# A change to a kernel

A Trainium2 kernel in Tile. Each change is traced through the code before it is run; then its result is given, and at the end why.

## The inputs

The reference program's inputs, by name, type and shape:

~~~text
x: float32 [64, 32, 256]
ctx_512: float32 [64, 257, 64]
L0_xattn_Wq: float32 [256, 256]
L0_xattn_Wkv_expand: float32 [512, 64]
L0_xattn_Wout: float32 [256, 256]
L0_attn_g_norm: float32 [256]
L0_attn_Wq: float32 [256, 2048]
L0_attn_Wkv: float32 [256, 256]
L0_attn_Wout: float32 [2048, 256]
L0_attn_g_out: float32 [256]
L0_ffn_Wr: float32 [16, 256]
L0_ffn_br: float32 [16]
L0_ffn_W1: float32 [1024, 256]
L0_ffn_W2: float32 [256, 1024]
L1_xattn_Wq: float32 [2048, 256]
L1_xattn_w_kc_q: float32 [16, 128, 192]
L1_xattn_w_kc_kv: float32 [16, 128, 64]
L1_xattn_W_qr: float32 [16, 192, 64]
L1_xattn_W_kr: float32 [16, 64, 64]
L1_xattn_Wo: float32 [256, 2048]
L1_attn_Wq: float32 [16, 256, 16]
L1_attn_bq: float32 [16, 16]
L1_attn_Wk: float32 [4, 256, 16]
L1_attn_bk: float32 [4, 16]
L1_attn_Wv: float32 [4, 256, 16]
L1_attn_bv: float32 [4, 16]
L1_ffn_router_w: float32 [256, 8]
L1_ffn_gate_w: float32 [8, 256, 512]
L1_ffn_up_w: float32 [8, 256, 512]
L1_ffn_down_w: float32 [8, 512, 256]
~~~

## The kernel

This version passes the check below. Parts that the changes do not touch are left out, as marked.

~~~python
from contextlib import ExitStack
import concourse.bass as bass
import concourse.tile as tile
from concourse import mybir
from concourse._compat import with_exitstack
F32 = mybir.dt.float32
AF = mybir.ActivationFunctionType
ALU = mybir.AluOpType
AX = mybir.AxisListType
PSUM = bass.MemoryType.PSUM
P = 128
B, S, D = 64, 32, 256
NT = B * S // P
NG = NT // 4
KC = D // P
NKV, DC = 257, 64
NH = 16
NE = 8
NS = NT + NE - 1
NR = NE * B * S + NE * P
DP = D + 4
FE = 3072
# ... lines 23 to 29 left out
def bc(ap, axis, n):
    shape = list(ap.shape)
    shape.insert(axis, n)
    return ap.unsqueeze(axis).to_broadcast(shape)
@with_exitstack
def perceiver_kernel(ctx: ExitStack, tc: tile.TileContext, a: dict, out: bass.AP):
    nc = tc.nc
    const = ctx.enter_context(tc.tile_pool(name="const", bufs=1))
    xtp = ctx.enter_context(tc.tile_pool(name="xtp", bufs=2))
    xnp = ctx.enter_context(tc.tile_pool(name="xnp", bufs=4))
    small = ctx.enter_context(tc.tile_pool(name="small", bufs=4))
    dram = ctx.enter_context(tc.tile_pool(name="dram", bufs=1, space=bass.MemoryType.DRAM))
    wc = ExitStack()
    wab = ExitStack()
    wd = ExitStack()
    wcp = wc.enter_context(tc.tile_pool(name="wcp", bufs=1, side="right"))
    wabp = wab.enter_context(tc.tile_pool(name="wabp", bufs=1, side="right"))
    wa = ExitStack()
    wap = wa.enter_context(tc.tile_pool(name="wap", bufs=1, side="right"))
    def weight(pool, name, shape):
        return pool.tile(shape, F32, name=name)
    def sm(name, shape):
        return small.tile(shape, F32, tag=name.split("_")[0], name=name)
    cst = const.tile([P, C_N], F32, name="cst")
    xf = [const.tile([P, DP], F32, tag=f"x{t}", name=f"x{t}") for t in range(NT)]
    xs = [x[:, :D] for x in xf]
    for t in range(4):
        nc.sync.dma_start(xs[t], a["x"][t * P : (t + 1) * P, :])
# ... lines 58 to 75 left out
        src_ = a["ctxa"].rearrange("d (t c) -> d t c", c=P)[:, 4 * g : 4 * g + 4, :]
        nc.sync.dma_start(ctxa[0:DC, 4 * g : 4 * g + 4, :], src_)
        nc.sync.dma_start(ctxa[DC:P, 4 * g : 4 * g + 4, 0:64], src_[:, :, 64:P])
    load_ctxa(0)
    a_o = weight(wap, "a_o", [P, KC, D])
# ... lines 81 to 90 stand in the diff
    m8 = cst[:, C_M8 : C_M8 + 8]
    m4 = cst[:, C_M4 : C_M4 + 4]
    caus = cst[:, C_CAUS : C_CAUS + S]
    desc = cst[:, C_DESC : C_DESC + 16]
    pad = const.tile([P, DP], F32, name="pad")
    def write_pad(n_):
        nc.vector.memset(pad, 0.0)
        nc.vector.memset(pad[:, D : D + 1], 2.0 * B * S)
        r0 = n_ * NE * P
        nc.sync.dma_start(
            srt[r0 : r0 + NE * P].rearrange("(j p) c -> p j c", p=P), bc(pad, 1, NE)
        )
    srt = dram.tile([NR, DP], F32, name="srt")
# ... lines 104 to 111 left out
    def rstd_of(mv, n, name, power=False):
        if power:
            rs = sm(f"lnr_{name}", [P, n])
            nc.gpsimd.tensor_scalar(rs, mv[:, :, 1], EPS, None, ALU.add)
            nc.gpsimd.tensor_tensor(rs, rs, mhalf[:, 0:n], ALU.pow)
            return rs
        ve = sm(f"lnv_{name}", [P, n])
        nc.vector.tensor_scalar_add(ve, mv[:, :, 1], EPS)
        sd = sm(f"lns_{name}", [P, n])
        nc.scalar.activation(sd, ve, AF.Sqrt)
        rs = sm(f"lnr_{name}", [P, n])
        nc.vector.reciprocal(rs, sd)
        return rs
    def stats(mv_slot, src, name):
        st = sm(f"lnb_{name}", [P, 6])
        nc.vector.bn_stats(st, src)
        nc.vector.bn_aggr(mv_slot, st)
    def ln_scale(mv, name, twice=False, power=False):
        rs = rstd_of(mv, 4, name, power)
        if twice:
            v2 = sm(f"lnw_{name}", [P, 4, 2])
            nc.vector.tensor_tensor(v2[:, :, 1], mv[:, :, 1], rs, ALU.mult)
            nc.vector.tensor_tensor(v2[:, :, 1], v2[:, :, 1], rs, ALU.mult)
            rs2 = rstd_of(v2, 4, f"{name}b", power)
            nc.vector.tensor_tensor(rs2, rs2, rs, ALU.mult)
            rs = rs2
        sh = sm(f"lnh_{name}", [P, 4])
        nc.vector.scalar_tensor_tensor(sh, mv[:, :, 0], -1.0, rs, ALU.mult, ALU.mult)
        return rs, sh
    def ln_out(x_, rs, sh, i, name, act=False):
        y = xnp.tile([P, D], F32, tag="xn", name=f"xn_{name}_{i}")
# ... lines 143 to 156 left out
    def ln_group(g, name, twice=False, act=False, power=False):
        mv = sm(f"lnm_{name}{g}", [P, 4, 2])
# ... lines 159 to 162 left out
    def norm(g, part, name, mvs, lat):
# ... lines 164 to 171 left out
        else:
            if part == 2:
                mv, rs = mvs[g]
# ... lines 175 to 180 left out
    def transposed(xn, ps, g, name, gain=None):
        xT = xtp.tile([P, KC, 512], F32, tag="xT", name=f"xT_{name}{g}")
        for k in range(KC):
            tp = ps.tile([P, 512], F32, tag="mm", name=f"tp_{name}{g}_{k}")
# ... lines 185 to 193 left out
    def transposed_part(xn, xT, ps, k, name):
        tp = ps.tile([P, 512], F32, tag="mm", name=f"tp_{name}_{k}")
# ... lines 196 to 212 left out
    def heads_on_partitions(s, ps, t, work, name):
        pt = ps.tile([P, 512], F32, tag="PT", name=f"ptp_{name}{t}")
        sf = s.rearrange("p h k -> p (h k)")
        for c in range(4):
            nc.tensor.transpose(pt[:, c * P : (c + 1) * P], sf[:, c * P : (c + 1) * P], ident)
        pT = work.tile([P, 4, P], F32, tag="pT", name=f"pT_{name}{t}")
        nc.scalar.copy(pT.rearrange("p c q -> p (c q)"), pt)
        return pT
# ... lines 221 to 251 left out
    mbp = mbw.enter_context(tc.tile_pool(name="mbp", bufs=8))
# ... lines 253 to 259 left out
        xT = latT[g]
# ... lines 261 to 264 left out
            kv_ps = ps.tile([P, D], F32, tag="mm", name=f"kvp{g}_{i}")
# ... lines 266 to 286 left out
        kT_ps = ps.tile([P, 512], F32, tag="mm", name=f"kTp{g}")
# ... lines 288 to 292 left out
    with tc.tile_pool(name="wA", bufs=2) as work, tc.tile_pool(
        name="psA", bufs=1, space=PSUM
    ) as ps1, tc.tile_pool(
        name="psA2", bufs=2, space=PSUM
    ) as ps2, tc.manual_schedule(engines={mybir.EngineType.PE}):
# ... lines 298 to 305 left out
        feats, sc, vals, turned, ctxo = {}, {}, {}, {}, {}
        def group(g, part):
# ... lines 308 to 313 left out
            if part == 0:
                feats[g][2] = transposed(lat.pop(g), ps2, g, "a")
            qT, kd, xT = feats[g]
            for o in range(KC):
                osl = slice(o * P, (o + 1) * P)
                if part == 1:
                    q_ps = ps2.tile([P, 512], F32, tag="mm", name=f"qa{g}_{o}")
# ... lines 321 to 324 left out
                    nc.scalar.copy(qT[:, o, :], q_ps)
                if part == 2:
                    k_ps = ps2.tile([P, 512], F32, tag="mm", name=f"ka{g}_{o}")
# ... lines 328 to 341 left out
        def score(t):
            g, i = divmod(t, 4)
            qT, kd, _ = feats[g]
            s_ps = ps1.tile([P, 4, 512], F32, tag="S", name=f"S_a{t}")
            scores(s_ps, qT, kd, i)
            sc[t] = softmax_rows(s_ps, t, work, "a")
        def power(t):
            nc.scalar.activation(sc[t], sc[t], AF.Exp)
        def share(t):
            s = sc[t]
            su = sm(f"su_a{t}", [P, NH])
            nc.vector.tensor_reduce(su, s, AX.X, ALU.add)
# ... lines 354 to 359 stand in the diff
            for jj in range(2):
                for z in range(2):
                    zs = slice(64 * z, 64 * z + 64)
                    for r in range(4):
                        nc.tensor.matmul(
                            v_ps[z][32 * r : 32 * r + 32, jj * D : (jj + 1) * D],
                            ctxa[zs, t, jj * S : (jj + 1) * S],
                            a_kv[zs, D : 2 * D],
                            start=True,
                            stop=True,
                            tile_position=(64 * z, 32 * r),
                        )
            for z in range(2):
                for jj in range(2):
                    nc.vector.tensor_tensor(
                        vd[:, 2 * z + jj],
                        v_ps[z][:, jj * D : (jj + 1) * D].rearrange(
                            "p (c h d) -> p c h d", c=4, h=4
                        ),
                        bc(bc(m4, 2, 16), 1, 4),
                        ALU.mult,
                    )
        def gather(t):
            pT, vd = turned.pop(t), vals.pop(t)
            o_ps = ps1.tile([P, KC, P], F32, tag="o", name=f"oa{t}")
            for j in range(4):
                for c in range(4):
                    p0 = 64 * (c % 2)
                    nc.tensor.matmul(
                        o_ps[p0 : p0 + 64, c // 2, j * S : (j + 1) * S],
                        vd[:, j, c].rearrange("p h d -> p (h d)"),
                        pT[:, c, j * S : (j + 1) * S],
# ... lines 392 to 395 left out
            nc.scalar.copy(oT, o_ps)
            if 2 <= t < 10:
                z, h4 = divmod(t - 2, 4)
# ... lines 399 to 409 left out
        def project(t):
            oT = ctxo.pop(t)
            y_ps = ps1.tile([P, D], F32, tag="o", name=f"ya{t}")
# ... lines 413 to 417 left out
        warm = ps2.tile([P, 256], F32, tag="mm", name="warm")
        zero = work.tile([P, 256], F32, tag="s", name="zero")
        nc.vector.memset(zero, 0.0)
        for _ in range(18):
# ... lines 422 to 461 left out
    def choose_turn(g, ps, work):
        xn = choice[g]
        xT = choice[g] = work.tile([P, KC, 512], F32, tag="xTr", name=f"xTr{g}", bufs=1)
        for k in range(KC):
            tp = ps.tile([P, 512], F32, tag="mm", name=f"tpr{g}_{k}")
# ... lines 467 to 472 left out
    def choose_blocks(g, ps, work):
        xT = choice[g]
        lg = work.tile([P, 4, 16], F32, tag="lg", name=f"lgc{g}", bufs=1)
        l_ps = ps.tile([P, 4, 16], F32, tag="mm", name=f"lpc{g}")
# ... lines 477 to 490 left out
        su = sm(f"suc_{g}", [P, 4])
# ... lines 492 to 516 left out
        mT_ps = ps.tile([16, 512], F32, tag="mm", name=f"mTp{g}")
# ... lines 518 to 540 left out
    def output(g, hs, i, ps, tag):
        y_ps = ps.tile([P, D], F32, tag=tag, name=f"yc{g}_{i}")
# ... lines 543 to 599 left out
    with tc.tile_pool(name="wB", bufs=2) as work, tc.tile_pool(
        name="psB", bufs=1, space=PSUM
    ) as ps1, tc.tile_pool(name="psB2", bufs=2, space=PSUM) as ps2, tc.manual_schedule(
        engines={
# ... lines 604 to 608 left out
    ):
# ... lines 610 to 640 left out
            q_ps = ps2.tile([P, 2, 256], F32, tag="mm", name=f"qb{pair}_{h2}")
# ... lines 642 to 662 left out
        def similar(t):
# ... lines 664 to 666 left out
            s_ps = ps1.tile([P, 512], F32, tag="S", name=f"Sb{t}")
# ... lines 668 to 688 left out
        def scale(t):
            s_ps, rq = sims[t]
            nc.vector.reciprocal(rq, rq)
            pT = sims[t] = work.tile([P, 512], F32, tag="pT", name=f"pTb{t}")
            nc.vector.tensor_tensor(pT, s_ps, rq, ALU.mult)
        def power(t):
            nc.scalar.activation(sims[t], sims[t], AF.Exp)
        def share(t):
            pT = sims[t]
# ... lines 698 to 702 left out
        def gather(t):
            g, i = divmod(t, 4)
            kv, pT = keys[g][1], sims.pop(t)
            oT = ctxo[t] = work.tile([P, NH, P], F32, tag="oT", name=f"oTb{t}", bufs=1)
            av = [ps1.tile([P, 512], F32, tag="W", name=f"avb{t}_{j}", bufs=4) for j in range(4)]
            for j in range(4):
                jsl = slice(j * S, (j + 1) * S)
                nc.tensor.matmul(av[j], kv[jsl, i, P:], pT[jsl, :], start=True, stop=True)
            for j in range(4):
                jsl = slice(j * S, (j + 1) * S)
                avr = av[j].rearrange("p (h q) -> p h q", h=NH)
                if j % 2 == 0:
                    nc.vector.tensor_copy(oT[:, :, jsl], avr)
                else:
                    nc.scalar.copy(oT[:, :, jsl], avr)
        def project(t):
            oT = ctxo.pop(t)
            y_ps = outs[t] = ps1.tile([P, D], F32, tag="y", name=f"yb{t}")
# ... lines 721 to 724 left out
        def norm_stats(t):
            mv = sm(f"lnm_bo{t}", [P, 1, 2])
# ... lines 727 to 732 left out
        def norm_out(t):
            y_ps, mv, sd = outs.pop(t)
# ... lines 735 to 746 left out
        AHEAD = 10
        fetch(0, work)
        keys_norm(1)
        for n_ in range(AHEAD):
# ... lines 751 to 783 left out
        def spread(g):
            mb = []
            for f in range(8):
                mb.append(mbp.tile([P, 512], F32, tag="mb", name=f"mb{g}_{f}"))
# ... lines 788 to 793 left out
        for f, (slot, place) in enumerate(
            ((13, 2), (13, 3), (14, 0), (14, 1), (14, 2), (14, 3), (15, 0), (15, 1))
        ):
            at(slot, place, lambda f=f: ff_hidden(f))
        for i, (slot, place) in enumerate(((15, 2), (15, 3), (16, 0), (16, 1))):
# ... lines 799 to 801 left out
        for t in range(NT + 1):
            parts = [AHEAD + 4 * t + z for z in range(4)]
# ... lines 804 to 849 left out
    w1 = wd1.enter_context(tc.tile_pool(name="wD1", bufs=1))
    with tc.tile_pool(name="wC", bufs=2) as work, tc.tile_pool(
        name="psC", bufs=2, space=PSUM
    ) as ps2, tc.manual_schedule(
        engines={mybir.EngineType.PE, mybir.EngineType.Activation}
    ):
# ... lines 856 to 975 left out
        xT = xT_c1
# ... lines 977 to 979 left out
        for g in range(1, NG):
            hs = []
            for f in range(8):
                hs.append(work.tile([P, 512], F32, tag="h", name=f"hc{g}_{f}", bufs=9))
                hidden(g, f, xT, mb[f], hs[f], ps2, "h")()
            if g == 1:
                mb = spread(2)
                xn = ln_group(2, "c", power=True)
# ... lines 988 to 990 left out
            if g == 3:
                xn = ln_group(0, "d", power=True)
# ... lines 993 to 998 left out
            for i in range(4):
                output(g, hs, i, ps2, "y")
                if (g, i) == (1, 1):
                    xT = transposed(xn, ps2, 2, "c")
# ... lines 1003 to 1007 left out
                if g == 3 and i == 0:
                    latT[0] = transposed(xn, ps2, 0, "d")
# ... lines 1010 to 1019 left out
    with mbw, wd1:
        wd.close()
        wc.close()
        wep = ctx.enter_context(tc.tile_pool(name="wep", bufs=1, side="right"))
        with tc.tile_pool(name="wD", bufs=2) as work, tc.tile_pool(
            name="psD", bufs=1, space=PSUM
# ... lines 1026 to 1032 stand in the diff
                e_w.tile([P, 4, 4, 4, NH + 1], F32, name=f"vde{z}", bufs=1) for z in range(3)
            ]
            def e_values():
                for vd_ in vd:
                    nc.gpsimd.memset(vd_, 0.0)
# ... lines 1038 to 1040 left out
            def e_bias(t):
                x4 = xs[t].rearrange("p (c h d) -> p c h d", c=4, h=4)
                bv = vec[:, V_BV : V_BV + DC].rearrange("p (c d) -> p c d", c=4)
                nc.gpsimd.tensor_tensor(x4, x4, bc(bv, 2, 4), ALU.add)
# ... lines 1045 to 1048 left out
                    xtp.tile([P, KC, 512], F32, tag="xT", name=f"xT_e{g}"),
                )
            def e_features(g, part, o, ps):
# ... lines 1052 to 1054 left out
                q_ps = ps.tile([P, 512], F32, tag="mm", name=f"qe{g}_{o}_{part}")
# ... lines 1056 to 1076 left out
            NB = B
# ... lines 1078 to 1121 left out
            def score(b):
                ct = rot[b // 4][0]
                qT = queries[b // 8]
                probs[b] = pb = work.tile([P, 2, 2, NKV], F32, tag="pp", name=f"pp{b}", bufs=3)
                for u in range(2):
                    s_ps = ps2.tile([P, 2, 512], F32, tag="S", name=f"Sd{b}_{u}")
                    for hh in range(2):
                        hs = slice(64 * hh, 64 * hh + 64)
# ... lines 1130 to 1138 left out
                    pp = pb[:, u]
# ... lines 1140 to 1158 left out
            def turn(b):
                pT = work.tile([P, 2, 512], F32, tag="pT", name=f"pTd{b}")
                for c in range(2):
                    pt = ps2.tile([P, 512], F32, tag="PT", name=f"pt{b}_{c}")
# ... lines 1163 to 1178 left out
            def gather(b):
                t, j = divmod(b, 4)
                if j == 0:
                    ctxo[t] = work.tile([P, 8, P], F32, tag="co", name=f"co{t}")
                na, (pT, o_ps) = rot[t][1], probsT.pop(b)
                for c in range(2):
                    for hh in range(2):
                        nc.tensor.matmul(
                            o_ps[64 * hh : 64 * hh + 64, 0, :],
                            na[:, j, c, :],
                            pT[:, c, hh * 256 : (hh + 1) * 256],
                            start=(c == 0),
                            stop=(c == 1),
                        )
                nc.vector.tensor_copy(
                    ctxo[t][:, :, j * S : (j + 1) * S],
                    o_ps[:, 0, :].rearrange("p (r q) -> p r q", r=8),
                )
            def project(t):
                co = ctxo.pop(t)
                y_ps = ps1.tile([P, D], F32, tag="mm", name=f"yd{t}")
# ... lines 1200 to 1221 left out
                        latT[g] = xtp.tile([P, KC, 512], F32, tag="xT", name=f"xT_d{g}")
# ... lines 1223 to 1237 left out
            for b in range(NB + 2):
# ... lines 1239 to 1260 left out
                if b == 16:
# ... lines 1262 to 1276 left out
                    for z, v0 in enumerate((V_BQ, V_BK)):
# ... lines 1278 to 1289 left out
    fwp = ctx.enter_context(tc.tile_pool(name="fwp", bufs=1))
    fw = fwp.tile([P, NE * FE], F32, name="fw")
    def load_expert(e, n_):
        key, k_ = (("f_wg", KC), ("f_wu", KC), ("f_wd", 4))[n_]
        c0 = e * FE + n_ * 1024
        nc.vector.memset(fw[:, c0 : c0 + 1], 0.0)
        nc.sync.dma_start(
            fw[:, c0 : c0 + 1024].rearrange("p (k i) -> p k i", k=k_),
            a[key][e].rearrange("(k p) i -> p k i", p=P),
        )
    w1 = ctx.enter_context(tc.tile_pool(name="wF1", bufs=1))
# ... lines 1301 to 1314 left out
    ntile = numbers("ntile", [[1, NS]], 0, NS)
    token = numbers("token", [[P, NT]], 1, NT)
    base = numbers("base", [[B * S, NE]], 0, NE)
    oh = w1.tile([P, NT, NE], F32, name="oh")
    cum = w1.tile([P, NT + 1, NE], F32, name="cum")
    nc.vector.memset(cum[:, 0, :], 0.0)
    done = w1.tile([P, NE], F32, name="done")
    nc.vector.memset(done, 0.0)
# ... lines 1323 to 1359 stand in the diff
        for i in range(n_):
            nc.tensor.transpose(
                tp[:, i * P : (i + 1) * P], xn[i][:, k * P : (k + 1) * P], ident
            )
        nc.scalar.copy(xT[:, k, :], tp)
    def route(ts, ps, tag):
        n_, t0 = len(ts), ts[0]
        xT = rows.pop(ts)[1]
        l_ps = ps.tile([P, n_, NE], F32, tag=tag, name=f"lpf{t0}")
        for i in range(n_):
            for k in range(KC):
                nc.tensor.matmul(
                    l_ps[:, i, :],
                    xT[:, k, i * P : (i + 1) * P],
                    f_r[:, k, :],
                    start=(k == 0),
                    stop=(k == KC - 1),
                )
        rt = sm(f"rtf_{t0}", [P, n_, NE])
        nc.scalar.activation(rt, l_ps, AF.Exp, scale=-1.0)
        nc.vector.tensor_scalar_add(rt, rt, 1.0)
        nc.vector.reciprocal(rt, rt)
        mx = sm(f"mxf_{t0}", [P, n_])
        nc.vector.tensor_reduce(mx, rt, AX.X, ALU.max)
        nc.vector.tensor_tensor(rt, rt, bc(mx, 2, NE), ALU.is_equal)
        nc.vector.tensor_tensor(rt, rt, bc(desc[:, 0:NE], 1, n_), ALU.mult)
        m2 = sm(f"m2f_{t0}", [P, n_])
        nc.vector.tensor_reduce(m2, rt, AX.X, ALU.max)
        nc.vector.tensor_tensor(oh[:, t0 : t0 + n_, :], rt, bc(m2, 2, NE), ALU.is_equal)
        for i, t in enumerate(ts):
            nc.vector.tensor_add(cum[:, t + 1, :], cum[:, t, :], oh[:, t, :])
            nc.gpsimd.tensor_copy(xf[t][:, D + 1 : D + 2], mx[:, i : i + 1])
    def places(ts, ps, tag):
        n_ = len(ts)
        gs = slice(ts[0], ts[0] + n_)
        rank = ps.tile([P, n_ * NE], F32, tag=tag, name=f"rank{ts[0]}")
        nc.tensor.matmul(
            rank, tri, oh[:, gs, :].rearrange("p t e -> p (t e)"), start=True, stop=False
        )
        nc.tensor.matmul(
            rank, one, cum[:, gs, :].rearrange("p t e -> p (t e)"), start=False, stop=True
        )
        sl = sm(f"slr_{ts[0]}", [P, n_, NE])
        nc.vector.tensor_tensor(
            sl, rank.rearrange("p (t e) -> p t e", e=NE), bc(base, 1, n_), ALU.add
        )
        nc.vector.tensor_tensor(sl, sl, oh[:, gs, :], ALU.mult)
        slf = sm(f"slf_{ts[0]}", [P, n_])
        nc.vector.tensor_reduce(slf, sl, AX.X, ALU.add)
        for i, t in enumerate(ts):
            place[t] = slf[:, i : i + 1]
    def send(t):
        nc.vector.tensor_copy(slots[:, t : t + 1], place.pop(t))
        d = nc.gpsimd.indirect_dma_start(
            out=srt,
            out_offset=bass.IndirectOffsetOnAxis(ap=slots[:, t : t + 1], axis=0),
            in_=xf[t],
            in_offset=None,
        ).ins
# ... lines 1419 to 1436 stand in the diff
        L = NE - 1
        te = w1.tile([P, n, L], F32, tag="te", name=f"te{n_tok}")
        nc.vector.tensor_tensor(
            te, bc(ntile[:, 0:n], 2, L), bc(upto[:, 0:L], 1, n), ALU.is_ge
        )
        tef = w1.tile([P, n], F32, tag="tef", name=f"tef{n_tok}")
        nc.vector.tensor_reduce(tef, te, AX.X, ALU.add)
        tei = w1.tile([P, n], I32, name=f"tei{n_tok}")
        nc.vector.tensor_scalar_mul(tef, tef, float(FE))
# ... lines 1446 to 1459 stand in the diff
        rowi = w1.tile([P, n], I32, name=f"rowi{n_tok}")
        nc.vector.tensor_copy(rowi, row)
        if not last:
            nc.vector.tensor_scalar(upto, upto, float(n), 0.0, ALU.subtract, ALU.max)
# ... lines 1464 to 1479 stand in the diff
            if g >= NG or part == 3:
                return []
            if part == 0:
                e_group_start(g)
# ... lines 1484 to 1487 left out
            return [lambda o=o: e_features(g, part, o, ps2) for o in range(KC)]
        def bias(g, part):
            for i in range(2 * part, 2 * part + 2):
                e_bias(4 * g + i)
# ... lines 1492 to 1498 stand in the diff
            nc.scalar.activation(sc[t], sc[t], AF.Exp)
        def values(t):
            g, i = divmod(t, 4)
            v_ps = ps1.tile([P, 4, DC], F32, tag="v", name=f"ve{t}")
            for j in range(4):
                for k in range(KC):
                    for r in range(4):
                        nc.tensor.matmul(
                            v_ps[32 * r : 32 * r + 32, j, :],
                            feats[g][2][:, k, i * P + j * S : i * P + (j + 1) * S],
                            e_v[:, k, :],
                            start=(k == 0),
                            stop=(k == KC - 1),
                        )
            return v_ps
        def place_values(t, v_ps):
            for r in range(4):
                rs = slice(32 * r, 32 * r + 32)
                dst = vd[t % 3][rs].rearrange("p j c h d -> p (j c) h d")[:, :, r, :NH]
                src = v_ps[rs].rearrange("p j (c d) -> p (j c) d", c=4)
                if r == 0:
                    nc.vector.tensor_copy(dst, src)
                else:
                    nc.scalar.copy(dst, src)
        def gather(t):
            pT = turned.pop(t)
            o_ps = ps1.tile([P, NH, NH + 1], F32, tag="o", name=f"oe{t}")
            for c in range(4):
                for j in range(4):
                    nc.tensor.matmul(
                        o_ps[j * S : (j + 1) * S, 4 * c : 4 * c + 4, :],
                        pT[:, c, j * S : (j + 1) * S],
                        vd[t % 3][:, j, c].rearrange("p h d -> p (h d)"),
                        start=True,
                        stop=True,
                    )
            ri = sm(f"ri_e{t}", [P, NH])
            nc.vector.reciprocal(ri, o_ps[:, :, NH])
            on = work.tile([P, D], F32, tag="on", name=f"one{t}", bufs=1)
            nc.vector.tensor_tensor(
# ... lines 1539 to 1558 stand in the diff
        power(0)
# ... lines 1560 to 1750 stand in the diff
    c[:, C_ID : C_ID + P] = np.eye(P)
    c[:, C_BLK : C_BLK + P] = (p[:, None] // S) == (p[None, :] // S)
    c[:, C_M8 : C_M8 + 8] = (p[:, None] // 16) == np.arange(8)
    c[:, C_M4 : C_M4 + 4] = (p[:, None] // S) == np.arange(4)
# ... lines 1755 to 1757 left out
    inv = f(1.0) / np.power(f(10000.0), np.arange(0, DC, 2, dtype=f) / f(DC), dtype=f)
    fr = np.arange(NKV, dtype=f)[:, None] * inv[None, :]
    sin = np.repeat(np.sin(fr), 2, axis=-1)
    cos = np.repeat(np.cos(fr), 2, axis=-1)
# ... lines 1762 to 1773 left out
def kernel(**inputs):
# ... lines 1775 to 1778 left out
    ctx = i["ctx_512"]
# ... lines 1780 to 1787 left out
    vecs[:, V_BK : V_BK + KC] = np.repeat(i["L1_attn_bk"], 4, axis=0).reshape(KC, P).T
    ctxn = np.zeros((B, NKV + 1, DC), dt)
    ctxn[:, :NKV] = ctx
    arrays = {
# ... lines 1792 to 1794 left out
        "x": i["x"].reshape(B * S, D),
        "ctxa": ctx[:, :S, :].transpose(2, 0, 1).reshape(DC, B * S),
        "ctxT": ctx[:, _key_order(np), :].transpose(2, 0, 1),
# ... lines 1798 to 1831 left out
~~~

## The check

Each version is built for the chip and then run in the instruction-level simulator with its race detector on. The run must end, and the outputs must be finite and agree with the reference within bounds. A version can fail by a data race, a semaphore race, a deadlock, NaN or inf, wrong values, a read of memory that it has not written, or a refusal by the build. The simulator fills memory that was never written with NaN and refuses most reads of bytes that still belong to an earlier tile. Tile gives a tile its slot at its first write; tiles of one tag take their slots in the order in which the code first writes them, while other ready work may be reordered; a deadlock over slots is found when the kernel is built. The race detector takes semaphore waits and drains, with what follows from them, as order. Queue order serves between TensorE's matmuls and transposes, except in the row-tile case below; on another engine it does not order a compute instruction's write after an earlier compute instruction's read, whatever the distance. It also counts as data races, when nothing orders them, two engines on one PSUM bank and 32-partition quadrant, reads included; two matmuls from different row tiles of one tiling mode into one bank and quadrant; and two Pool instructions in which different Q7 cores both read or both write the same 16 partitions, the cores being counted from each operand's start partition. A wait on an engine's compute instruction covers its earlier compute instructions. Most reads of SBUF or PSUM bytes last written under another tensor's name are refused, padding included.

## Change 1, to the kernel above

~~~diff
--- before.py
+++ after.py
@@ -81,10 +81,14 @@
     nc.sync.dma_start(a_o, a["a_woT"].rearrange("(k p) o -> p k o", p=P))
     vec = const.tile([P, V_N], F32, name="vec")
     nc.sync.dma_start(vec, a["vecs"])
-    for t in range(4, NT):
+    for t in range(4, 8):
         nc.sync.dma_start(xs[t], a["x"][t * P : (t + 1) * P, :])
     for g in range(1, NG):
         load_ctxa(g)
+    def load_x(g, sign):
+        for t in range(4 * g, 4 * g + 4):
+            nc.gpsimd.tensor_copy(xs[t][:, 0:1], sign[:, 0:1])
+            nc.sync.dma_start(xs[t], a["x"][t * P : (t + 1) * P, :])
     nc.sync.dma_start(cst[:, C_COST:], a["consts"][:, C_COST:])
     ident = cst[:, C_ID : C_ID + P]
     blk = cst[:, C_BLK : C_BLK + P]
@@ -354,6 +358,8 @@
             ri = sm(f"ri_a{t}", [P, NH])
             nc.vector.reciprocal(ri, su)
             nc.gpsimd.tensor_tensor(s, s, bc(ri, 2, S), ALU.mult)
+            if t < 2:
+                load_x(2 + t, su)
         def values(t):
             vd = vals[t] = work.tile([P, 4, 4, 4, NH], F32, tag="vd", name=f"vda{t}", bufs=3)
             v_ps = [ps2.tile([P, 512], F32, tag="mm", name=f"va{t}_{z}") for z in range(2)]
@@ -1026,7 +1032,7 @@
         ) as ps1, tc.tile_pool(
             name="psD2", bufs=2, space=PSUM
         ) as ps2, tc.manual_schedule(engines={mybir.EngineType.PE}):
-            we0 = ExitStack()
+            we0 = ctx.enter_context(ExitStack())
             e_w = we0.enter_context(tc.tile_pool(name="wE0", bufs=2, side="right"))
             feats = {}
             vd = [
@@ -1323,37 +1329,41 @@
     slots = w1.tile([P, NT], mybir.dt.uint32, name="slots")
     for t in range(NT):
         nc.gpsimd.tensor_copy(xf[t][:, D : D + 1], token[:, t : t + 1])
+    ROUTED = ((0, 1, 2, 3),) + tuple((t, t + 1) for t in range(4, NT, 2))
     rows = {}
     sent = []
     loads = []
     place = {}
     def route_stats(t):
-        g, i = divmod(t, 4)
-        if i == 0:
-            rows[g] = sm(f"lnf_{g}", [P, 4, 2])
-        stats(rows[g][:, i, :], xs[t], f"f{t}")
-    def route_norm(ts):
-        g, i0 = divmod(ts[0], 4)
+        ts = next(ts for ts in ROUTED if t in ts)
+        if t == ts[0]:
+            rows[ts] = sm(f"lnf_{t}", [P, 4, 2])
+        stats(rows[ts][:, t - ts[0], :], xs[t], f"f{t}")
+        if t == ts[-1]:
+            route_scale(ts)
+    def route_scale(ts):
         n_ = len(ts)
-        mv = rows[g][:, i0 : i0 + n_, :]
-        sc2 = sm(f"lnq_f{ts[0]}", [P, 4, 2])
+        mv = rows[ts][:, 0:n_, :]
+        sc2 = rows[ts] = sm(f"lnq_f{ts[0]}", [P, 4, 2])
         rs = rstd_of(mv, n_, f"f{ts[0]}", True)
         nc.gpsimd.tensor_copy(sc2[:, :n_, 0], rs)
         nc.gpsimd.tensor_tensor(rs, rs, mv[:, :, 0], ALU.mult)
         nc.gpsimd.tensor_scalar(sc2[:, :n_, 1], rs, -1.0, None, ALU.mult)
-        rows[ts] = []
+        for i, t in enumerate(ts):
+            nc.gpsimd.tensor_copy(xf[t][:, D + 2 : DP], sc2[:, i, :])
+    def route_norm(ts):
+        sc2, rows[ts] = rows[ts], []
         for i, t in enumerate(ts):
             y = xnp.tile([P, D], F32, tag="xn", name=f"xn_f{t}")
             nc.scalar.activation(
                 y, xs[t], AF.Identity, scale=sc2[:, i, 0:1], bias=sc2[:, i, 1:2]
             )
             rows[ts].append(y)
-            nc.gpsimd.tensor_copy(xf[t][:, D + 2 : DP], sc2[:, i, :])
     def route_turn(ts, k, work, ps, tag):
         n_ = len(ts)
         if k == 0:
             rows[ts] = rows[ts], work.tile(
-                [P, KC, n_ * P], F32, tag=f"xTf{n_}", name=f"xTf{ts[0]}", bufs=1
+                [P, KC, n_ * P], F32, tag="xTf", name=f"xTf{ts[0]}", bufs=1
             )
         xn, xT = rows[ts]
         tp = ps.tile([P, n_ * P], F32, tag=tag, name=f"tpf{ts[0]}_{k}")
@@ -1419,18 +1429,20 @@
         for e in sent + loads:
             tc.declare_no_dep(d, e.name, reason="rows of different tokens")
         sent.append(d)
-    def give_out(n_tok, n, ps, tag):
-        last = n_tok == NT
+    EARLY = (10, 12, 14, NT)
+    FIRST = [0] + [(P * n_ - NE * (P - 1) + P - 1) // P for n_ in EARLY[:3]] + [NS]
+    def give_out(n_tok, ps, tag):
+        last, z = n_tok == NT, EARLY.index(n_tok)
+        n = FIRST[z + 1] - FIRST[z]
         cnt = ps.tile([P, NE], F32, tag=tag, name=f"cnt{n_tok}")
         nc.tensor.matmul(cnt, one, cum[:, n_tok, :], start=True, stop=True)
-        yield
         n_t = w1.tile([P, NE, NT], F32, tag="n_t", name=f"n_t{n_tok}")
         nc.vector.tensor_tensor(
             n_t, bc(cnt, 2, NT), bc(n128 if last else n128e, 1, NE), ALU.is_gt
         )
         left = w1.tile([P, NE], F32, tag="left", name=f"left{n_tok}")
         nc.vector.tensor_reduce(left, n_t, AX.X, ALU.add)
-        if n_tok > 12:
+        if n_tok > EARLY[0]:
             nc.vector.tensor_sub(left, left, done)
         upto = w1.tile([P, NE], F32, tag="upto", name=f"upto{n_tok}")
         nc.vector.tensor_tensor_scan(upto, one[:, 0:NE], left, 0.0, ALU.mult, ALU.add)
@@ -1446,14 +1458,14 @@
         nc.vector.tensor_copy(tei, tef)
         step = w1.tile([P, L], F32, tag="step", name=f"step{n_tok}")
         nc.vector.tensor_scalar(step, left[:, 0:L], -1.0, float(NT), ALU.mult, ALU.add)
-        if n_tok > 12:
+        if n_tok > EARLY[0]:
             nc.vector.tensor_sub(step, step, done[:, 0:L])
             nc.vector.tensor_add(step, step, done[:, 1:NE])
         nc.vector.tensor_tensor(te, te, bc(step, 1, n), ALU.mult)
         row = w1.tile([P, n], F32, tag="row", name=f"row{n_tok}")
         nc.vector.tensor_reduce(row, te, AX.X, ALU.add)
         nc.vector.tensor_add(row, row, ntile[:, 0:n])
-        if n_tok > 12:
+        if n_tok > EARLY[0]:
             nc.vector.tensor_scalar(row, row, done[:, 0:1], float(P), ALU.add, ALU.mult)
         else:
             nc.vector.tensor_scalar_mul(row, row, float(P))
@@ -1464,16 +1476,19 @@
             nc.vector.tensor_sub(left, left, upto)
             nc.vector.tensor_scalar_max(left, left, 0.0)
             nc.vector.tensor_add(done, done, left)
-        yield rowi, tei
+        return rowi, tei
     with tc.tile_pool(name="wE", bufs=2) as work, tc.tile_pool(
         name="psE", bufs=1, space=PSUM
-    ) as ps1, tc.tile_pool(name="psE2", bufs=1, space=PSUM) as ps2, tc.manual_schedule(
+    ) as ps1, tc.manual_schedule(
         engines={
             mybir.EngineType.PE,
             mybir.EngineType.DVE,
             mybir.EngineType.Activation,
         }
     ):
+        ps2 = ps1
+        s_banks = ExitStack()
+        ps_s = s_banks.enter_context(tc.tile_pool(name="psES", bufs=1, space=PSUM))
         sc, turned, mvs = {}, {}, {}
         lat[1] = lat["e1"]
         def group(g, part):
@@ -1492,7 +1507,7 @@
         def score(t):
             g, i = divmod(t, 4)
             qT, kd, xT = feats[g]
-            s_ps = ps1.tile([P, 4, 512], F32, tag="S", name=f"S_e{t}")
+            s_ps = ps_s.tile([P, 4, 512], F32, tag="S", name=f"S_e{t}")
             scores(s_ps, qT, kd, i)
             sc[t] = softmax_rows(s_ps, t, work, "e")
         def power(t):
@@ -1539,20 +1554,59 @@
                 on.rearrange("p (h d) -> p h d", h=NH), o_ps[:, :, :NH], bc(ri, 2, 16), ALU.mult
             )
             nc.gpsimd.tensor_tensor(xs[t], xs[t], on, ALU.add)
-        most, rest = (12, 13, 14), (15,)
+        R = ROUTED
+        steps_n = {6: R[0], 8: R[1], 10: R[2], 11: R[3], 13: R[4]}
+        steps_r = {7: R[0], 9: R[1], 11: R[2], 12: R[3], 14: R[4]}
+        sends = {
+            7: (0,), 8: (1,), 9: (2, 3), 10: (4, 5), 11: (6,), 12: (7, 8), 13: (9,), 14: (10, 11)
+        }
         def router_parts(t):
-            g, z = divmod(t - 5, 4)
-            ts = tuple(range(4 * g, 4 * g + 4))
             fns = []
-            if 0 <= g < 3:
-                if z == 0:
-                    fns += [lambda k=k: route_turn(ts, k, work, ps2, "mm") for k in range(KC)]
-                if z == 1:
-                    fns.append(lambda: route(ts, ps2, "mm"))
-                if z == (1 if g == 2 else 2):
-                    fns.append(lambda: places(ts, ps2, "mm"))
+            if t == 13:
+                fns.append(lambda: None)
+            if t in steps_r:
+                fns.append(lambda: route(steps_r[t], ps2, "mm"))
+            if t in steps_n:
+                fns += [lambda k=k: route_turn(steps_n[t], k, work, ps2, "mm") for k in range(KC)]
+            if t in steps_r:
+                fns.append(lambda: places(steps_r[t], ps2, "mm"))
             return fns
-        sends = {8: (0,), 9: (1,), 10: (2,), 11: (3,), 12: (4, 5), 13: (6, 7), 14: (8, 9, 10, 11)}
+        landed = mybir.DependencyInfo(mybir.DependencyClass.Sync, mybir.DependencyReason.DATA)
+        rows_of, made = {}, {}
+        table = {}
+        def give(n_tok, ps, tag):
+            table[EARLY.index(n_tok)] = give_out(n_tok, ps, tag)
+        def level(j):
+            return sum(j >= f for f in FIRST[1:4])
+        def load_rows(j):
+            z = level(j)
+            rowi = table[z][0]
+            r = work.tile([P, DP], F32, tag="r", name=f"r{j}", bufs=7)
+            row = nc.sync.value_load(
+                rowi[0:1, j - FIRST[z] : j - FIRST[z] + 1], min_val=0, max_val=NR - P
+            )
+            ld = nc.sync.dma_start(r, srt[bass.ds(row, P), :]).ins
+            for d in sent:
+                tc.add_manual_dep(ld, d.name, landed, reason="rows of any token")
+            loads.append(ld)
+            rows_of[j] = [r]
+        def rows_norm(j):
+            r = rows_of[j][0]
+            xn = work.tile([P, D], F32, tag="xn", name=f"xns{j}")
+            nc.vector.tensor_scalar(
+                xn, r[:, :D], r[:, D + 2 : D + 3], r[:, D + 3 : D + 4], ALU.mult, ALU.add
+            )
+            ti = work.tile([P, 1], mybir.dt.uint32, tag="ti", name=f"ti{j}", bufs=4)
+            nc.vector.tensor_copy(ti, r[:, D : D + 1])
+            rows_of[j] += [ti, xn]
+        def rows_turn(j):
+            xn = rows_of[j].pop()
+            tp = ps1.tile([P, KC, P], F32, tag=next(banks["a"]), name=f"tps{j}")
+            for k in range(KC):
+                nc.tensor.transpose(tp[:, k, :], xn[:, k * P : (k + 1) * P], ident)
+            xT = work.tile([P, KC, P], F32, tag="xTs", name=f"xTs{j}")
+            nc.scalar.copy(xT, tp)
+            rows_of[j].append(xT)
         v_ps = {}
         score(0)
         v_ps[0] = values(0)
@@ -1560,191 +1614,162 @@
         for fn in group(1, 0) + group(1, 1):
             fn()
         place_values(0, v_ps.pop(0))
-        for t in range(NT + 1):
+        for t in range(NT - 1):
             parts = group(t // 4 + 1, t % 4) if t > 1 else []
+            n_own = len(parts)
             parts += router_parts(t)
-            if t == NT - 1:
-                given = give_out(12, 5, ps2, "mm")
-                parts.append(lambda: next(given))
-            if t + 1 < NT:
-                score(t + 1)
+            if t == EARLY[0] + 3:
+                parts.append(lambda: give(EARLY[0], ps2, "mm"))
+            score(t + 1)
             for fn in parts[:1]:
                 fn()
             if t > 0:
                 gather(t - 1)
+            if n_own < 2 and t in steps_n:
+                route_norm(steps_n[t])
             for fn in parts[1:2]:
                 fn()
-            if t + 1 < NT:
-                v_ps[t + 1] = values(t + 1)
+            if n_own > 1 and t in steps_n:
+                route_norm(steps_n[t])
+            v_ps[t + 1] = values(t + 1)
             for fn in parts[2:3]:
                 fn()
-            if t + 1 < NT:
-                power(t + 1)
-            if t < NT:
-                turned[t] = heads_on_partitions(sc.pop(t), ps1, t, work, "e")
+            power(t + 1)
+            turned[t] = heads_on_partitions(sc.pop(t), ps1, t, work, "e")
             for fn in parts[3:]:
                 fn()
-            if t + 1 < NT:
-                place_values(t + 1, v_ps.pop(t + 1))
-            if t == NT - 1:
-                table = {0: next(given)}
-            if t >= NT - 1:
-                route_stats(t - 1)
-                route_norm(most if t < NT else rest)
+            place_values(t + 1, v_ps.pop(t + 1))
             for n_ in range(2 * t, 2 * t + 2):
                 if n_ < 3 * NE:
                     load_expert(n_ // 3, n_ % 3)
             norm(t // 4 + 2, t % 4, "e", mvs, lat)
             if t % 4 in (0, 3) and 0 < (t + 1) // 4 < NG - 1:
                 bias((t + 1) // 4 + 1, t % 4 == 0)
-            if 0 < t < NT - 1:
+            if 0 < t:
                 route_stats(t - 1)
-                if t % 4 == 0:
-                    route_norm(tuple(range(t - 4, t)))
             for t_ in sends.get(t, ()):
                 send(t_)
-    we0.close()
-    with tc.tile_pool(name="wF", bufs=2) as work:
-        landed = mybir.DependencyInfo(mybir.DependencyClass.Sync, mybir.DependencyReason.DATA)
-        with tc.tile_pool(name="psF", bufs=2, space=PSUM) as ps2, tc.manual_schedule(
-            engines={
-                mybir.EngineType.PE,
-                mybir.EngineType.DVE,
-                mybir.EngineType.Activation,
-            }
-        ):
-            def load_rows(j):
-                z = 0 if j < 5 else 5 if j < 8 else 8
-                rowi = table[z][0]
-                r = work.tile([P, DP], F32, tag="r", name=f"r{j}", bufs=8)
-                row = nc.sync.value_load(
-                    rowi[0:1, j - z : j - z + 1], min_val=0, max_val=NR - P
-                )
-                ld = nc.sync.dma_start(r, srt[bass.ds(row, P), :]).ins
-                for d in sent:
-                    tc.add_manual_dep(ld, d.name, landed, reason="rows of any token")
-                loads.append(ld)
-                rows_of[j] = [r]
-            def rows_norm(j):
-                r = rows_of[j][0]
-                xn = work.tile([P, D], F32, tag="xn", name=f"xns{j}")
-                nc.vector.tensor_scalar(
-                    xn, r[:, :D], r[:, D + 2 : D + 3], r[:, D + 3 : D + 4], ALU.mult, ALU.add
-                )
-                ti = work.tile([P, 1], mybir.dt.uint32, tag="ti", name=f"ti{j}", bufs=4)
-                nc.vector.tensor_copy(ti, r[:, D : D + 1])
-                rows_of[j] += [ti, xn]
-            def rows_turn(j):
-                xn = rows_of[j].pop()
-                tp = ps2.tile([P, KC, P], F32, tag="tp", name=f"tps{j}")
+            if t == EARLY[0] + 3:
+                for j in range(FIRST[1]):
+                    load_rows(j)
+        s_banks.close()
+        ps_gu = s_banks.enter_context(tc.tile_pool(name="psF", bufs=2, space=PSUM))
+        banks = {"a": iter(("v", "PT") * 99), "b": iter(("mm", "o") * 99)}
+        def gate_up(j, z, xT, off):
+            pp = ps_gu.tile([P, 512], F32, tag="gu"[z], name=f"{'gu'[z]}s{j}")
+            for k in range(KC):
+                nc.tensor.matmul(
+                    pp,
+                    xT[:, k, :],
+                    fw[:, bass.ds(off + (z * 1024 + k * 512), 512)],
+                    start=(k == 0),
+                    stop=(k == KC - 1),
+                )
+            return pp
+        def turn_hidden(j, h):
+            tp = ps1.tile([P, 4, P], F32, tag=next(banks["a"]), name=f"tph{j}")
+            for c in range(4):
+                nc.tensor.transpose(tp[:, c, :], h[:, c * P : (c + 1) * P], ident)
+            hT = work.tile([P, 4, P], F32, tag="pT", name=f"hTs{j}")
+            nc.vector.tensor_copy(hT, tp)
+            return hT
+        def down(j, r, ti, off, hT):
+            y_ps = ps1.tile([P, D], F32, tag=next(banks["b"]), name=f"ys{j}")
+            for c in range(4):
+                nc.tensor.matmul(
+                    y_ps,
+                    hT[:, c, :],
+                    fw[:, bass.ds(off + (2048 + c * D), D)],
+                    start=(c == 0),
+                    stop=(c == 3),
+                )
+            o = work.tile([P, D], F32, tag="o", name=f"os{j}", bufs=3)
+            nc.vector.scalar_tensor_tensor(
+                o, y_ps, r[:, D + 1 : D + 2], r[:, :D], ALU.mult, ALU.add
+            )
+            nc.gpsimd.indirect_dma_start(
+                out=out,
+                out_offset=bass.IndirectOffsetOnAxis(ap=ti, axis=0),
+                in_=o,
+                in_offset=None,
+                bounds_check=B * S - 1,
+                oob_is_err=False,
+            )
+        p12, p14 = ROUTED[-2], ROUTED[-1]
+        def mm():
+            return ps1, next(banks["b"])
+        def loads_to(j):
+            for j_ in range(len(rows_of) + len(gone), min(j, NS)):
+                load_rows(j_)
+        def norms_to(j):
+            for j_ in range(len(normed), min(j, NS)):
+                normed.append(j_)
+                rows_norm(j_)
+        gone, normed = [], []
+        norms_to(1)
+        turned[NT - 1] = heads_on_partitions(sc.pop(NT - 1), ps1, NT - 1, work, "e")
+        gather(NT - 2)
+        route_norm(p12)
+        rows_turn(0)
+        for j in range(NS + 1):
+            if j < NS:
+                z = level(j)
+                off = nc.tensor.value_load(
+                    table[z][1][0:1, j - FIRST[z] : j - FIRST[z] + 1],
+                    min_val=0,
+                    max_val=(NE - 1) * FE,
+                )
+                g_ps = gate_up(j, 0, rows_of[j][2], off)
+            if j == 0:
+                give(EARLY[1], *mm())
+                loads_to(FIRST[2])
+                gather(NT - 1)
+                route_stats(NT - 2)
                 for k in range(KC):
-                    nc.tensor.transpose(tp[:, k, :], xn[:, k * P : (k + 1) * P], ident)
-                xT = work.tile([P, KC, P], F32, tag="xTs", name=f"xTs{j}")
-                nc.scalar.copy(xT, tp)
-                rows_of[j].append(xT)
-            def gate_up(j, z, xT, off):
-                pp = ps2.tile([P, 512], F32, tag="gu"[z], name=f"{'gu'[z]}s{j}")
+                    route_turn(p12, k, work, *mm())
+            if j == 1:
+                places(p12, *mm())
+                for t in p12:
+                    send(t)
+            if j == 3:
+                places(p14, *mm())
+                for t in p14:
+                    send(t)
+            if j > 0:
+                made[j - 1][1] = turn_hidden(j - 1, made[j - 1][1])
+            if j < NS:
+                u_ps = gate_up(j, 1, rows_of[j][2], off)
+                if j == 0:
+                    route(p12, *mm())
+                h = work.tile([P, 512], F32, tag="s", name=f"hs{j}")
+                nc.scalar.activation(h, g_ps, AF.Silu)
+                nc.vector.tensor_tensor(h, h, u_ps, ALU.mult)
+                made[j] = [off, h]
+            if j == 0:
+                route_stats(NT - 1)
+            if j == 1:
                 for k in range(KC):
-                    nc.tensor.matmul(
-                        pp,
-                        xT[:, k, :],
-                        fw[:, bass.ds(off + (z * 1024 + k * 512), 512)],
-                        start=(k == 0),
-                        stop=(k == KC - 1),
-                    )
-                return pp
-            def turn_hidden(j, h):
-                tp = ps2.tile([P, 4, P], F32, tag="tp", name=f"tph{j}")
-                for c in range(4):
-                    nc.tensor.transpose(tp[:, c, :], h[:, c * P : (c + 1) * P], ident)
-                hT = work.tile([P, 4, P], F32, tag="hT", name=f"hTs{j}")
-                nc.vector.tensor_copy(hT, tp)
-                return hT
-            def down(j, r, ti, off, hT):
-                y_ps = ps2.tile([P, D], F32, tag="y", name=f"ys{j}")
-                for c in range(4):
-                    nc.tensor.matmul(
-                        y_ps,
-                        hT[:, c, :],
-                        fw[:, bass.ds(off + (2048 + c * D), D)],
-                        start=(c == 0),
-                        stop=(c == 3),
-                    )
-                o = work.tile([P, D], F32, tag="o", name=f"os{j}", bufs=3)
-                nc.vector.scalar_tensor_tensor(
-                    o, y_ps, r[:, D + 1 : D + 2], r[:, :D], ALU.mult, ALU.add
-                )
-                nc.gpsimd.indirect_dma_start(
-                    out=out,
-                    out_offset=bass.IndirectOffsetOnAxis(ap=ti, axis=0),
-                    in_=o,
-                    in_offset=None,
-                    bounds_check=B * S - 1,
-                    oob_is_err=False,
-                )
-            rows_of = {}
-            made = {}
-            for j in range(5):
-                load_rows(j)
-            for k in range(KC):
-                route_turn(most, k, work, ps2, "y")
-            for j in range(2):
-                rows_norm(j)
-            rows_turn(0)
-            def router(n_):
-                if n_ == 0:
-                    route(most, ps2, "y")
-                elif n_ == 1:
-                    for k in range(KC):
-                        route_turn(rest, k, work, ps2, "y")
-                elif n_ == 2:
-                    places(most, ps2, "y")
-                    for t in most:
-                        send(t)
-                elif n_ == 3:
-                    given = give_out(15, 3, ps2, "y")
-                    next(given)
-                    table[5] = next(given)
-                    for j in range(5, 8):
-                        load_rows(j)
-                elif n_ == 4:
-                    route(rest, ps2, "y")
-                elif n_ == 5:
-                    places(rest, ps2, "y")
-                    send(rest[0])
-                elif n_ == 6:
-                    given = give_out(NT, NS - 8, ps2, "y")
-                    next(given)
-                    table[8] = next(given)
-            for j in range(NS + 1):
-                if j < NS:
-                    z = 0 if j < 5 else 5 if j < 8 else 8
-                    off = nc.tensor.value_load(
-                        table[z][1][0:1, j - z : j - z + 1], min_val=0, max_val=(NE - 1) * FE
-                    )
-                    g_ps = gate_up(j, 0, rows_of[j][2], off)
-                if j == 0:
-                    router(0)
-                if j > 0:
-                    made[j - 1][1] = turn_hidden(j - 1, made[j - 1][1])
-                if j < NS:
-                    u_ps = gate_up(j, 1, rows_of[j][2], off)
-                    h = work.tile([P, 512], F32, tag="h", name=f"hs{j}")
-                    nc.scalar.activation(h, g_ps, AF.Silu)
-                    nc.vector.tensor_tensor(h, h, u_ps, ALU.mult)
-                    made[j] = [off, h]
-                router(2 * j + 1)
-                if j + 1 < NS:
-                    rows_turn(j + 1)
-                if j > 0:
-                    r, ti, _ = rows_of.pop(j - 1)
-                    down(j - 1, r, ti, *made.pop(j - 1))
-                if j < 3:
-                    router(2 * j + 2)
-                if 3 <= j and j + 5 < NS:
-                    load_rows(j + 5)
-                if j + 2 < NS:
-                    rows_norm(j + 2)
+                    route_turn(p14, k, work, *mm())
+                give(EARLY[2], *mm())
+                loads_to(FIRST[3])
+            if j < 2:
+                norms_to(j + 2)
+            if j + 1 < NS:
+                rows_turn(j + 1)
+            if j == 0:
+                route_norm(p14)
+            if j == 2:
+                route(p14, *mm())
+            if j > 0:
+                r, ti, _ = rows_of.pop(j - 1)
+                gone.append(j - 1)
+                down(j - 1, r, ti, *made.pop(j - 1))
+            if j == 3:
+                give(NT, *mm())
+            if j >= 3:
+                loads_to(j + 5)
+            norms_to(j + 3)
+        s_banks.close()
 def _constants(np):
     c = np.zeros((P, C_N), np.float32)
     p = np.arange(P)
~~~

### Trace

1. The hunks in order.
- H1: loads of `xs[8..15]` leave the prologue; new `load_x` writes `xs[t][:, 0:1]` on GpSimd from `sign`, then DMAs all of `xs[t]`.
- H2: `share(0)` and `share(1)` call `load_x(2, su)` and `load_x(3, su)`.
- H3: `we0` moves into `ctx`; `wE0` stays open to the end.
- H4: `ROUTED` groups; tags `lnf`, `lnq`; `route_scale` split off; one tag `xTf`, bufs=1.
- H5, H6: `give_out` becomes a function; `EARLY`, `FIRST`; `done` thresholds.
- H7, H8: `psE2` is gone, `ps2 = ps1`; tag `S` moves to `psES`.
- H9: router tables; `load_rows`, `rows_norm`, `rows_turn` move into `wE`; `r` bufs 7.
- H10: the loop ends at t=14; the expert loop runs inside `wE`/`psE`, with `psF` opened after `s_banks.close()`; tags `s`, `pT`, `v`, `PT`, `mm`, `o` are reused.

2. H1, H2. `su` is written by `tensor_reduce` before the copy. The copy and the DMA write the same tile, so Tile orders them, and the DMA overwrites column 0. Both GpSimd operands start at partition 0. Is `xs[8]` read in code before `share(0)`, or `xs[12]` before `share(1)`? The phase A schedule is left out, so this stays open. Groups 2 and 3 first belong to tiles 8 and 12.

3. H4. Stats of tile t-1 come at the end of trip t, so `route_scale` fires at trips 4, 6, 8, 10, 12 for R[0] to R[4]. `route_norm` follows at 6, 8, 10, 11, 13, each later than its scale. At most two `lnq` tiles live against 4 slots. `xf[t][:, D+2:DP]` is written in `route_scale`, `D+1` in `route`, both before `send`. For two-tile groups only `[:, 0:n_]` is read.

4. Order inside trips. Trip 6: `group(2,2)` gives two parts if lines 1484 to 1487 fall through to the printed return, so `n_own > 1` and `route_norm` comes after `parts[1:2]`, ahead of the turns at indices 2 and 3. Trip 8 has the same form. Trip 10: `route_norm(R[2])`, then turns. Trip 11: part 3, empty own list, parts are route(R2), turn, turn, places(R2); `route_norm(R3)` sits after `parts[:1]`, before the first turn. The single `xTf` slot is read by route(R2) first, then rewritten. Trip 12: route(R3), places(R3). Trip 13: filler, turn, turn, give(10). Trip 14: route(R4), places(R4). Each send follows its `places`: tiles 0-3 placed at 7, 4-5 at 9, 6-7 at 11, 8-9 at 12, 10-11 at 14.

5. `xn` tag of `xnp`, 4 slots. Trip 6 takes four tiles; both turns finish in that trip. If `norm` takes `xn` tiles at the end of trip 6 or 7, `group(3,0)` consumes them at trip 8, ahead of `route_norm(R1)`. If it holds tiles of group 2, they go at trip 4. Which part allocates is in lines left out; from trip 8 `norm` gets g=4.

6. `slf`, 4 slots. R0 is released at send(3), trip 9; R1 at trip 10; R2 at send(7), trip 12; R3 at trip 13. Never more than two live.

7. `FIRST`. 8·127=1016. n=10: 391//128=3. n=12: 647//128=5. n=14: 903//128=7. `FIRST=[0,3,5,7,23]`, so levels hold 3, 2, 2 and 16 tiles. The passing code used 5 for 12 tokens tiles, which agrees, and 8 for 15: (1920-1016+127)//128=8. `ntile[:, 0:16]` fits 23 columns. `done` is subtracted for 12, 14, 16 and is zero at 10.

8. Are the rows sent before the loads? give(10) at trip 13 reads `cum[:,10]`, written by route(R3) at trip 12. send(9) precedes `load_rows(0..2)` in trip 13. give(12) at j=0 follows sends 10 and 11 at trip 14. give(14) at j=1 follows route(p12) at j=0 and the sends of p12 early in j=1. give(16) at j=3 follows route(p14) at j=2 and its sends. The loop `for d in sent: tc.add_manual_dep(...)` makes each load wait on all of them. Later scatters are declared independent of earlier loads; those loads read only full 128-row tiles, and later ranks land past them.

9. PSUM. `psE` holds `v`, `o`, `PT`, `mm`, one bank each: 4. `psES` holds 4, total 8. After the close, `psF` holds `g` and `u` at 2 each, again 8. The last `S` reader is in score(15), trip 14. The largest new tiles are `[P,4,P]` and `[P,512]`, 2 KiB, one bank.

10. Slot order on those tags. `v_ps[15]` is released by `place_values(15)` in trip 14, before `rows_turn(0)` takes `v`. Every `a` and `b` tile is read out inside the function that creates it, so no tile is held across the next of its tag. `g` and `u` are read in their own iteration.

11. `pT`, 2 slots. turned[14] and turned[15] are live together; turned[13] went in trip 14. gather(14) follows at once, gather(15) at j=0, and the first `hTs` is at j=1. Tag `s`: `sc[15]` is consumed before `hs0`; `hs{j-1}` is turned before `hs{j}` is made.

12. `r`, 7 slots. Loads 0-2, then 3-4 at j=0, then 5-6 at j=1: seven. `down(0)` at j=1, `down(1)` at j=2, `down(2)` at j=3. `loads_to(8)` at j=3 adds r7; live are 3-7. Afterwards five stay live. `len(rows_of)+len(gone)` counts the loaded tiles correctly.

13. `xn` of `work` (2 slots) and `ti` (4). j=0: norm 1, turn 1, norm 2. j=1: turn 2, norm 3. j=2: turn 3, `down(1)`, norm 4. From then: norm j+2 after turn j+1, two at most. `ti` live after j=2: 2, 3, 4. norm 7 at j=5 needs r7, loaded at j=3 from `table[3]`. At j=22 `norms_to` is capped at 23, and j=23 finishes `down(22)`.

14. Tail routing. p12 is scaled at trip 14 (stats of 13). `route_stats(14)` follows gather(14); `route_stats(15)` follows gather(15) and scales p14, then `route_norm(p14)`, turns at j=1 after route(p12) has read `xTf`. `xnp` holds two tiles at a time.

15. SBUF. `wE0` and `wE` now coexist with the expert tags. Added to `wE`: `r` 7·1040=7280, `xn` 2048, `xTs` 2048, `o` 3072, `ti` small: about 14.5 KiB; `xTf` does not grow. Known residents: `fw` 96 KiB, `xf` 16.3, `xtp` 8, `xnp` 4, `mbp` 16 if still open. The Trainium skill, "SBUF — State Buffer", gives about 208 KiB usable per partition. Sizes of `cst`, `wep` and `wE0` are left out, so the total cannot be formed.

16. Weighing. No printed line gives a certain fault. Open risks, by order met: SBUF space at build, a slot cycle on `xnp` with `norm`, an early read of `xs[8..15]` in phase A. The riskiest new access is the early read of `srt` in `load_rows(0..2)`, closed by `tc.add_manual_dep(ld, d.name, landed, ...)` after send(9) and by `FIRST[1]=3`. The forecast is a pass.

Verdict before the run: it passes the check (chance of passing: 66 in 100).

### Result

The version passed the check.

## Why change 1 passed

A near version deadlocked:

~~~text
DeadlockException: Deadlock detected!
Tile tpf10_0_11345 (needed by I-11346, InstMatmult from kernel.py::1371) is waiting for a slot of tag 'mm' of pool 'psE' (bufs=1); all of that tag's slots are held by cnt10_11316.
If the tiles on a line above must be live at the same time, raise bufs= for their tag or give some of them another tag.
  line 1856, in kernel: with tile.TileContext(nc) as tc:
~~~

From that version to this one (the hunks that bear on the fault; 8 others are left out):

~~~diff
--- before.py
+++ after.py
@@ -1437,5 +1437,4 @@
         cnt = ps.tile([P, NE], F32, tag=tag, name=f"cnt{n_tok}")
         nc.tensor.matmul(cnt, one, cum[:, n_tok, :], start=True, stop=True)
-        yield
         n_t = w1.tile([P, NE, NT], F32, tag="n_t", name=f"n_t{n_tok}")
         nc.vector.tensor_tensor(
@@ -1478,5 +1477,5 @@
             nc.vector.tensor_scalar_max(left, left, 0.0)
             nc.vector.tensor_add(done, done, left)
-        yield rowi, tei
+        return rowi, tei
     with tc.tile_pool(name="wE", bufs=2) as work, tc.tile_pool(
         name="psE", bufs=1, space=PSUM
@@ -1616,6 +1620,5 @@
             parts += router_parts(t)
             if t == EARLY[0] + 3:
-                given = give_out(EARLY[0], ps2, "mm")
-                parts.insert(0, lambda: next(given))
+                parts.append(lambda: give(EARLY[0], ps2, "mm"))
             score(t + 1)
             for fn in parts[:1]:
@@ -1637,8 +1640,4 @@
                 fn()
             place_values(t + 1, v_ps.pop(t + 1))
-            if t == EARLY[0] + 3:
-                table = {0: next(given)}
-                for j in range(FIRST[1]):
-                    load_rows(j)
             for n_ in range(2 * t, 2 * t + 2):
                 if n_ < 3 * NE:
~~~

The fragile place is tag `mm` of `psE`, which has one slot (`bufs=1`). At trip 13, `route_turn` for tiles (10, 11) and `give_out(10)` both take it. The rule comes from the message: `tpf10_0` waits for a slot of `mm`, and `cnt10` holds it.

In the near version, `parts.insert(0, lambda: next(given))` wrote `cnt10` first and stopped at the `yield`. Its only reader, the `n_t` compare on VectorE, came at `table = {0: next(given)}`, after `place_values`. The likely cycle under `manual_schedule`: that compare queues behind the VectorE copy in `place_values(14)`, the copy needs the matmuls of `values(14)`, and those queue on TensorE behind the transposes into `tpf10_0`. The message names only the two tiles. Tile found the cycle while building, so no program existed.

Here the `yield` is gone, so the compare follows the `cnt` matmul directly. Also, `parts.append(lambda: give(EARLY[0], ps2, "mm"))` places it after both turns. In trip 13 no `mm` tile is held across the next one.

The original kernel had the same `yield`, but ran it at `t == NT - 1`, where `group` and `router_parts` return nothing, so no other `mm` tile came between.

The pass covers the build and the simulator; the chip was not run.

The trace in hindsight. Step 10 came closest, though it speaks of the tiles taken through `banks` after the trips, and `cnt10` of trip 13 is not one of them: "Every `a` and `b` tile is read out inside the function that creates it". The same holds for `cnt10` once `give_out` is a plain function, and step 4 gave the trip 13 order. Step 16 named the `srt` load as the riskiest access; the near version broke on the `mm` slot instead.

The sum in step 15 is slightly high: 7280 + 2048 + 2048 + 3072 = 14448 bytes, about 14.1 KiB, not 14.5.

Steps 2, 4 (the parts from `group`), 5, 9 (the last `S` reader), 11 (the tag of `sc`) and 15 rested on left-out lines. The result settles the three open doubts for the build and simulator: SBUF fits, `xnp` has no slot cycle with `norm`, and no early read of `xs[8..15]` was reported.

To carry over. When a change reorders work around a one-slot PSUM tag under `manual_schedule`, check that each tile's reader is written in code before the next tile of that tag is first written. Look hardest where a `yield` or a deferred call separates a matmul from its reader.
